# Inverse softmax sums in the attention phases: a narrow reciprocal followed by a broadcast copy, with the `rsum` semaphore counts adjusted

A Trainium2 kernel in raw Bass, reviewed for correctness before it was run.

## The reference

~~~python
import numpy as np
import jax
import jax.numpy as jnp
def _softmax(x, axis=-1):
    return jax.nn.softmax(x, axis=axis)
def _gelu(x):
    return jax.nn.gelu(x, approximate=True)
def _silu(x):
    return jax.nn.silu(x)
def _sigmoid(x):
    return jax.nn.sigmoid(x)
def _layernorm(x, axis=-1, eps=1e-05):
    m = jnp.mean(x, axis=axis, keepdims=True)
    v = jnp.var(x, axis=axis, keepdims=True)
    return (x - m) / jnp.sqrt(v + eps)
def _scatter_add(tgt, idx, src, axis=0):
    return tgt.at[idx].add(src)
def _segment_sum(src, seg, n):
    return jax.ops.segment_sum(src, seg, n)
kernel_name = 'mk_xattn_seq_d2_seqx_r4_68965a'
def setup_inputs(seed: int=0):
    np.random.seed(seed)
    _w = jnp.asarray
    def _rec_inputs():
        import jax
        import jax.numpy as jnp
        _rk = jax.random.key(seed)
        x = -0.000929 + 1 * jax.random.normal(jax.random.fold_in(_rk, 1), (8, 256, 256), jnp.float32)
        _lenS = 256 - jax.random.randint(jax.random.fold_in(_rk, 7), (8,), 0, max(1, 256 // 4) + 1, jnp.int32)
        _lenS2 = 120 - jax.random.randint(jax.random.fold_in(_rk, 8), (8,), 0, max(1, 120 // 4) + 1, jnp.int32)
        _ctx_768P = jax.random.normal(jax.random.fold_in(_rk, 11), (8, 16, 192), jnp.float32)
        _ctx_768c = jax.random.dirichlet(jax.random.fold_in(_rk, 511), 0.3 * jnp.ones((16,), jnp.float32), (8, 120))
        _ctx_768t = jnp.einsum('bsk,bkd->bsd', _ctx_768c, _ctx_768P)
        _ctx_768t = _ctx_768t * jax.lax.rsqrt(jnp.mean(jnp.square(_ctx_768t)) + 1e-12) * 0.953939
        ctx_768 = -5.15168e-05 + 0.999825 * (_ctx_768t + 0.3 * jax.random.normal(jax.random.fold_in(_rk, 611), (8, 120, 192), jnp.float32))
        return (x, ctx_768)
    x, ctx_768 = _rec_inputs()
    def _L0_xattn_setup():
        import jax, jax.numpy as jnp
        import numpy as np
        LN_EPS = 1e-05
        def _ln(x, g, b):
            m = jnp.mean(x, axis=-1, keepdims=True)
            v = jnp.mean((x - m) ** 2, axis=-1, keepdims=True)
            return (x - m) / jnp.sqrt(v + LN_EPS) * g + b
        key = jax.random.key(seed)
        ks = jax.random.split(key, 8)
        B, N, S, D, T = (16, 64, 512, 256, 192)
        def xavier(k, shape):
            fan_in, fan_out = shape
            lim = (6.0 / (fan_in + fan_out)) ** 0.5
            return jax.random.uniform(k, shape, minval=-lim, maxval=lim, dtype=jnp.float32)
        return {'prev_states': jax.random.normal(ks[0], (B, N, D), dtype=jnp.float32), 'input_tokens': jax.random.normal(ks[1], (B, S, T), dtype=jnp.float32), 'W_proj': xavier(ks[2], (T, D)), 'b_proj': jnp.zeros((D,), jnp.float32), 'g_state': jnp.ones((D,), jnp.float32), 'beta_state': jnp.zeros((D,), jnp.float32), 'g_input': jnp.ones((D,), jnp.float32), 'beta_input': jnp.zeros((D,), jnp.float32), 'g_out': jnp.ones((D,), jnp.float32), 'beta_out': jnp.zeros((D,), jnp.float32), 'W_u': xavier(ks[3], (2 * D, D)), 'b_u': jnp.full((D,), -1.0, jnp.float32), 'W_r': xavier(ks[4], (2 * D, D)), 'b_r': jnp.zeros((D,), jnp.float32), 'W_n': xavier(ks[5], (2 * D, D)), 'b_n': jnp.zeros((D,), jnp.float32)}
    _L0_xattn_all = _L0_xattn_setup()
    _L0_xattn_in = {k: v for k, v in _L0_xattn_all.items() if k in ('W_proj', 'b_proj', 'g_state', 'beta_state', 'g_input', 'beta_input', 'g_out', 'beta_out', 'W_u', 'b_u', 'W_r', 'b_r', 'W_n', 'b_n')}
    del _L0_xattn_all
    def _L1_xattn_setup():
        import jax, jax.numpy as jnp
        import numpy as np
        EPS = 1e-05
        HEADS = 16
        D_HEAD = 64
        SCALE = D_HEAD ** (-0.5)
        def layernorm(x, g, b):
            m = jnp.mean(x, axis=-1, keepdims=True)
            v = jnp.var(x, axis=-1, keepdims=True)
            return (x - m) * jax.lax.rsqrt(v + EPS) * g + b
        def attention(x, ctx, Wq, Wk, Wv, Wo, bo):
            b, n, _ = x.shape
            m = ctx.shape[1]
            q = (x @ Wq).reshape(b, n, HEADS, D_HEAD)
            k = (ctx @ Wk).reshape(b, m, HEADS, D_HEAD)
            v = (ctx @ Wv).reshape(b, m, HEADS, D_HEAD)
            sim = jnp.einsum('bihd,bjhd->bhij', q, k) * SCALE
            attn = jax.nn.softmax(sim, axis=-1)
            out = jnp.einsum('bhij,bjhd->bihd', attn, v).reshape(b, n, HEADS * D_HEAD)
            return out @ Wo + bo
        key = jax.random.key(seed)
        ks = jax.random.split(key, 16)
        dim, ctx_dim, inner = (256, 192, HEADS * D_HEAD)
        ff_inner = 4 * dim
        s = lambda k, *sh: jax.random.normal(k, sh, jnp.float32) * 0.02
        return {'x': jax.random.normal(ks[0], (2, 512, dim), jnp.float32), 'context': jax.random.normal(ks[1], (2, 77, ctx_dim), jnp.float32), 'ln1_g': jnp.ones((dim,), jnp.float32), 'ln1_b': jnp.zeros((dim,), jnp.float32), 'a1_Wq': s(ks[2], dim, inner), 'a1_Wk': s(ks[3], dim, inner), 'a1_Wv': s(ks[4], dim, inner), 'a1_Wo': s(ks[5], inner, dim), 'a1_bo': jnp.zeros((dim,), jnp.float32), 'ln2_g': jnp.ones((dim,), jnp.float32), 'ln2_b': jnp.zeros((dim,), jnp.float32), 'a2_Wq': s(ks[6], dim, inner), 'a2_Wk': s(ks[7], ctx_dim, inner), 'a2_Wv': s(ks[8], ctx_dim, inner), 'a2_Wo': s(ks[9], inner, dim), 'a2_bo': jnp.zeros((dim,), jnp.float32), 'ln3_g': jnp.ones((dim,), jnp.float32), 'ln3_b': jnp.zeros((dim,), jnp.float32), 'ff_Wp': s(ks[10], dim, 2 * ff_inner), 'ff_bp': jnp.zeros((2 * ff_inner,), jnp.float32), 'ff_Wo': s(ks[11], ff_inner, dim), 'ff_bo': jnp.zeros((dim,), jnp.float32)}
    _L1_xattn_all = _L1_xattn_setup()
    _L1_xattn_in = {k: v for k, v in _L1_xattn_all.items() if k in ('ln1_g', 'ln1_b', 'a1_Wq', 'a1_Wk', 'a1_Wv', 'a1_Wo', 'a1_bo', 'ln2_g', 'ln2_b', 'a2_Wq', 'a2_Wk', 'a2_Wv', 'a2_Wo', 'a2_bo', 'ln3_g', 'ln3_b', 'ff_Wp', 'ff_bp', 'ff_Wo', 'ff_bo')}
    del _L1_xattn_all
    return {'x': x, 'ctx_768': ctx_768, 'L0_xattn_W_proj': _L0_xattn_in['W_proj'], 'L0_xattn_b_proj': _L0_xattn_in['b_proj'], 'L0_xattn_g_state': _L0_xattn_in['g_state'], 'L0_xattn_beta_state': _L0_xattn_in['beta_state'], 'L0_xattn_g_input': _L0_xattn_in['g_input'], 'L0_xattn_beta_input': _L0_xattn_in['beta_input'], 'L0_xattn_g_out': _L0_xattn_in['g_out'], 'L0_xattn_beta_out': _L0_xattn_in['beta_out'], 'L0_xattn_W_u': _L0_xattn_in['W_u'], 'L0_xattn_b_u': _L0_xattn_in['b_u'], 'L0_xattn_W_r': _L0_xattn_in['W_r'], 'L0_xattn_b_r': _L0_xattn_in['b_r'], 'L0_xattn_W_n': _L0_xattn_in['W_n'], 'L0_xattn_b_n': _L0_xattn_in['b_n'], 'L1_xattn_ln1_g': _L1_xattn_in['ln1_g'], 'L1_xattn_ln1_b': _L1_xattn_in['ln1_b'], 'L1_xattn_a1_Wq': _L1_xattn_in['a1_Wq'], 'L1_xattn_a1_Wk': _L1_xattn_in['a1_Wk'], 'L1_xattn_a1_Wv': _L1_xattn_in['a1_Wv'], 'L1_xattn_a1_Wo': _L1_xattn_in['a1_Wo'], 'L1_xattn_a1_bo': _L1_xattn_in['a1_bo'], 'L1_xattn_ln2_g': _L1_xattn_in['ln2_g'], 'L1_xattn_ln2_b': _L1_xattn_in['ln2_b'], 'L1_xattn_a2_Wq': _L1_xattn_in['a2_Wq'], 'L1_xattn_a2_Wk': _L1_xattn_in['a2_Wk'], 'L1_xattn_a2_Wv': _L1_xattn_in['a2_Wv'], 'L1_xattn_a2_Wo': _L1_xattn_in['a2_Wo'], 'L1_xattn_a2_bo': _L1_xattn_in['a2_bo'], 'L1_xattn_ln3_g': _L1_xattn_in['ln3_g'], 'L1_xattn_ln3_b': _L1_xattn_in['ln3_b'], 'L1_xattn_ff_Wp': _L1_xattn_in['ff_Wp'], 'L1_xattn_ff_bp': _L1_xattn_in['ff_bp'], 'L1_xattn_ff_Wo': _L1_xattn_in['ff_Wo'], 'L1_xattn_ff_bo': _L1_xattn_in['ff_bo']}
def reference(x, ctx_768, L0_xattn_W_proj, L0_xattn_b_proj, L0_xattn_g_state, L0_xattn_beta_state, L0_xattn_g_input, L0_xattn_beta_input, L0_xattn_g_out, L0_xattn_beta_out, L0_xattn_W_u, L0_xattn_b_u, L0_xattn_W_r, L0_xattn_b_r, L0_xattn_W_n, L0_xattn_b_n, L1_xattn_ln1_g, L1_xattn_ln1_b, L1_xattn_a1_Wq, L1_xattn_a1_Wk, L1_xattn_a1_Wv, L1_xattn_a1_Wo, L1_xattn_a1_bo, L1_xattn_ln2_g, L1_xattn_ln2_b, L1_xattn_a2_Wq, L1_xattn_a2_Wk, L1_xattn_a2_Wv, L1_xattn_a2_Wo, L1_xattn_a2_bo, L1_xattn_ln3_g, L1_xattn_ln3_b, L1_xattn_ff_Wp, L1_xattn_ff_bp, L1_xattn_ff_Wo, L1_xattn_ff_bo):
    import jax
    import jax.numpy as jnp
    def _L0_xattn_ref(prev_states, input_tokens, W_proj, b_proj, g_state, beta_state, g_input, beta_input, g_out, beta_out, W_u, b_u, W_r, b_r, W_n, b_n):
        import jax, jax.numpy as jnp
        import numpy as np
        LN_EPS = 1e-05
        def _ln(x, g, b):
            m = jnp.mean(x, axis=-1, keepdims=True)
            v = jnp.mean((x - m) ** 2, axis=-1, keepdims=True)
            return (x - m) / jnp.sqrt(v + LN_EPS) * g + b
        D = prev_states.shape[-1]
        tok = input_tokens @ W_proj + b_proj
        scores = jnp.einsum('bnd,bsd->bns', prev_states, tok) / jnp.sqrt(jnp.float32(D))
        attn = jax.nn.softmax(scores, axis=-1)
        routed = jnp.einsum('bns,bsd->bnd', attn, tok)
        ps_n = _ln(prev_states, g_state, beta_state)
        in_n = _ln(routed, g_input, beta_input)
        concat = jnp.concatenate([ps_n, in_n], axis=-1)
        u = jax.nn.sigmoid(concat @ W_u + b_u)
        r = jax.nn.sigmoid(concat @ W_r + b_r)
        reset_in = jnp.concatenate([r * ps_n, in_n], axis=-1)
        cand = jnp.tanh(reset_in @ W_n + b_n)
        new_state = (1.0 - u) * prev_states + u * cand
        return _ln(new_state, g_out, beta_out)
    def _L1_xattn_ref(x, context, ln1_g, ln1_b, a1_Wq, a1_Wk, a1_Wv, a1_Wo, a1_bo, ln2_g, ln2_b, a2_Wq, a2_Wk, a2_Wv, a2_Wo, a2_bo, ln3_g, ln3_b, ff_Wp, ff_bp, ff_Wo, ff_bo):
        import jax, jax.numpy as jnp
        import numpy as np
        EPS = 1e-05
        HEADS = 16
        D_HEAD = 64
        SCALE = D_HEAD ** (-0.5)
        def layernorm(x, g, b):
            m = jnp.mean(x, axis=-1, keepdims=True)
            v = jnp.var(x, axis=-1, keepdims=True)
            return (x - m) * jax.lax.rsqrt(v + EPS) * g + b
        def attention(x, ctx, Wq, Wk, Wv, Wo, bo):
            b, n, _ = x.shape
            m = ctx.shape[1]
            q = (x @ Wq).reshape(b, n, HEADS, D_HEAD)
            k = (ctx @ Wk).reshape(b, m, HEADS, D_HEAD)
            v = (ctx @ Wv).reshape(b, m, HEADS, D_HEAD)
            sim = jnp.einsum('bihd,bjhd->bhij', q, k) * SCALE
            attn = jax.nn.softmax(sim, axis=-1)
            out = jnp.einsum('bhij,bjhd->bihd', attn, v).reshape(b, n, HEADS * D_HEAD)
            return out @ Wo + bo
        h = layernorm(x, ln1_g, ln1_b)
        x = attention(h, h, a1_Wq, a1_Wk, a1_Wv, a1_Wo, a1_bo) + x
        h = layernorm(x, ln2_g, ln2_b)
        x = attention(h, context, a2_Wq, a2_Wk, a2_Wv, a2_Wo, a2_bo) + x
        h = layernorm(x, ln3_g, ln3_b)
        p = h @ ff_Wp + ff_bp
        u, gate = jnp.split(p, 2, axis=-1)
        ff = u * jax.nn.gelu(gate, approximate=False) @ ff_Wo + ff_bo
        return ff + x
    x = _L0_xattn_ref(x, ctx_768, L0_xattn_W_proj, L0_xattn_b_proj, L0_xattn_g_state, L0_xattn_beta_state, L0_xattn_g_input, L0_xattn_beta_input, L0_xattn_g_out, L0_xattn_beta_out, L0_xattn_W_u, L0_xattn_b_u, L0_xattn_W_r, L0_xattn_b_r, L0_xattn_W_n, L0_xattn_b_n)
    x = _L1_xattn_ref(x, ctx_768, L1_xattn_ln1_g, L1_xattn_ln1_b, L1_xattn_a1_Wq, L1_xattn_a1_Wk, L1_xattn_a1_Wv, L1_xattn_a1_Wo, L1_xattn_a1_bo, L1_xattn_ln2_g, L1_xattn_ln2_b, L1_xattn_a2_Wq, L1_xattn_a2_Wk, L1_xattn_a2_Wv, L1_xattn_a2_Wo, L1_xattn_a2_bo, L1_xattn_ln3_g, L1_xattn_ln3_b, L1_xattn_ff_Wp, L1_xattn_ff_bp, L1_xattn_ff_Wo, L1_xattn_ff_bo)
    return x
_drawn_inputs = setup_inputs
def setup_inputs(seed=0):
    import zlib
    import numpy as np
    out = dict(_drawn_inputs(seed))
    spreads = {'L0_xattn_b_proj': (0.0, 0.1),
     'L0_xattn_g_state': (1.0, 0.2),
     'L0_xattn_beta_state': (0.0, 0.277),
     'L0_xattn_g_input': (1.0, 0.2),
     'L0_xattn_beta_input': (0.0, 0.1),
     'L0_xattn_g_out': (1.0, 0.2),
     'L0_xattn_beta_out': (0.0, 0.1),
     'L0_xattn_b_u': (-1.0, 0.2),
     'L0_xattn_b_r': (0.0, 0.8),
     'L0_xattn_b_n': (0.0, 0.1),
     'L1_xattn_ln1_g': (1.0, 0.6),
     'L1_xattn_ln1_b': (0.0, 0.399),
     'L1_xattn_a1_bo': (0.0, 0.1),
     'L1_xattn_ln2_g': (1.0, 0.6),
     'L1_xattn_ln2_b': (0.0, 0.8),
     'L1_xattn_a2_bo': (0.0, 0.1),
     'L1_xattn_ln3_g': (1.0, 0.6),
     'L1_xattn_ln3_b': (0.0, 0.8),
     'L1_xattn_ff_bp': (0.0, 0.508),
     'L1_xattn_ff_bo': (0.0, 0.1)}
    factors = {'L1_xattn_a1_Wq': 8.0, 'L1_xattn_a1_Wk': 8.0, 'L1_xattn_a2_Wq': 8.0, 'L1_xattn_a2_Wk': 8.0}
    for name, (base, spread) in spreads.items():
        noise = np.random.default_rng([zlib.crc32(name.encode()), seed]).standard_normal(out[name].shape)
        drawn = base * np.exp(spread * noise) if base else spread * noise
        out[name] = jnp.asarray(drawn.astype(out[name].dtype))
    for name, factor in factors.items():
        out[name] = (out[name] * factor).astype(out[name].dtype)
    return out
~~~

## The kernel before

This version passed the check below.

Parts that the change does not touch are left out, as marked.

~~~python
from collections import namedtuple
from contextlib import ExitStack
import concourse.bass as bass
from concourse import mybir
F32 = mybir.dt.float32
F32R = mybir.dt.float32r
ALU = mybir.AluOpType
ACT = mybir.ActivationFunctionType
AX = mybir.AxisListType
B, S, D = 8, 256, 256
SC, DC = 120, 192
HEADS, DH = 16, 64
PAIRS = HEADS // 2
FF = 1024
KT = D // 128
NT = S // 128
EPS = 1e-5
L0B = 2
L0T = L0B * NT
CH = 1024
STAGES = 4
VW = 3 * DH
PCOLS = ["L0_xattn_g_state", "L0_xattn_beta_state", "L0_xattn_g_input", "L0_xattn_beta_input",
# ... lines 24 to 26 left out
NPC = KT * len(PCOLS) + 2 * FF // 128
ROWS = ["L0_xattn_b_proj", "L0_xattn_g_out", "L0_xattn_beta_out", "L1_xattn_a1_bo", "L1_xattn_a2_bo", "L1_xattn_ff_bo"]
WSETS = [["L0_xattn_W_proj", "L0_xattn_W_r", "L0_xattn_W_u", "L0_xattn_W_n"],
# ... lines 30 to 32 left out
KTILES = {"L0_xattn_W_proj": 2, "L0_xattn_W_r": 4, "L0_xattn_W_u": 4, "L0_xattn_W_n": 4,
# ... lines 34 to 36 left out
NCOL = {w: D if w.startswith("L0") or w.endswith("Wo") else 2 * FF if w.endswith("Wp") else HEADS * DH for w in KTILES}
WIDTH = {w: KTILES[w] * NCOL[w] for w in KTILES}
WCHUNKS = [-(-sum(WIDTH[w] for w in ws) // CH) for ws in WSETS]
QCHUNKS = KT * HEADS * DH // CH
SPLITS = [(0, c) for c in range(4)] + [(1, c) for c in (4, 5, 6, 7, 0, 1, 2, 3)] + [(2, c) for c in range(8)] \
    + [(3, c) for c in range(6)]
EARLY = 8
AT_A1, AT_A2, AT_A2_WO, AT_FF = 12, 18, 20, 26
CHUNK_AT = [sum(WCHUNKS[:ph]) + c for ph, c in SPLITS]
Phase = namedtuple("Phase", "n sem cols gamma beta bias wo")
def build(nc, x, ctx_p, weights, params, rows, ident_in, x1_dram, x2_dram, x3_dram, out):
    es = ExitStack()
    with es:
        def sb(name, shape, dt=F32, where=es):
            return where.enter_context(nc.sbuf_tensor(name, shape, dt))
        def sem(name):
            return es.enter_context(nc.semaphore(name))
        WH = sb("w_hi", [128, 8 * CH], F32R)
        WL = sb("w_lo", [128, 8 * CH], F32R)
        stage = sb("w_stage", [128, STAGES, CH])
        pp = sb("params_pp", [128, NPC])
        rb = sb("rows_bc", [128, len(ROWS), D])
        ident = sb("ident", [128, 128])
        neg_half = sb("neg_half", [128, L0T])
        ones = sb("ones", [128, S])
        half_b = sb("half_b", [128, 2 * KT])
        mv = sb("mean_var", [128, L0T, 2])
        mv2 = sb("mean_var2", [128, L0T, 2])
        st6 = sb("bn6", [128, L0T, 6])
        rstd = sb("rstd", [128, L0T])
        rstd2 = sb("rstd2", [128, L0T])
        def pcol(name, kt):
            i = KT * PCOLS.index(name) + kt
            return pp[:, i:i + 1]
        def row(name):
            return rb[:, ROWS.index(name), :]
        with ExitStack() as l0:
            x0 = sb("l0_x", [128, L0T, D], where=l0)
            c0 = sb("l0_ctx", [SC, L0B, D], where=l0)
            xTf = sb("l0_xT", [128, KT, L0T * 128], where=l0)
            xTh = sb("l0_xT_hi", [128, KT, L0T * 128], F32R, where=l0)
            xTl = sb("l0_xT_lo", [128, KT, L0T * 128], F32R, where=l0)
            cTh = sb("l0_cT_hi", [128, KT, L0B * SC], F32R, where=l0)
            cTl = sb("l0_cT_lo", [128, KT, L0B * SC], F32R, where=l0)
            tTh = sb("l0_tokT_hi", [128, KT, L0B * SC], F32R, where=l0)
            tTl = sb("l0_tokT_lo", [128, KT, L0B * SC], F32R, where=l0)
            tkf = sb("l0_tok", [SC, L0B, D], where=l0)
            tkh = sb("l0_tok_hi", [SC, L0B, D], F32R, where=l0)
            tkl = sb("l0_tok_lo", [SC, L0B, D], F32R, where=l0)
            nm0 = sb("l0_negmax", [128, L0T], where=l0)
            nms0 = sb("l0_negmax_scaled", [128, L0T], where=l0)
            sum0 = sb("l0_sum", [128, L0T], where=l0)
            rs0 = sb("l0_rsum", [128, L0T], where=l0)
            p0 = sb("l0_p", [128, L0T, SC], where=l0)
            pTh0 = sb("l0_pT_hi", [SC, L0T * 128], F32R, where=l0)
            pTl0 = sb("l0_pT_lo", [SC, L0T * 128], F32R, where=l0)
            rt = sb("l0_routed", [128, L0T, D], where=l0)
            xh0 = sb("l0_xhat", [128, L0T, D], where=l0)
            psf = sb("l0_psT", [128, KT, L0T * 128], where=l0)
            psh = sb("l0_psT_hi", [128, KT, L0T * 128], F32R, where=l0)
            psl = sb("l0_psT_lo", [128, KT, L0T * 128], F32R, where=l0)
            inf = sb("l0_inT", [128, KT, L0T * 128], where=l0)
            inh = sb("l0_inT_hi", [128, KT, L0T * 128], F32R, where=l0)
            inl = sb("l0_inT_lo", [128, KT, L0T * 128], F32R, where=l0)
            tr = sb("l0_tanh_r", [128, KT, L0T * 128], where=l0)
            rph = sb("l0_rps_hi", [128, KT, L0T * 128], F32R, where=l0)
            rpl = sb("l0_rps_lo", [128, KT, L0T * 128], F32R, where=l0)
            tu = sb("l0_tanh_u", [128, KT, L0T * 128], where=l0)
            cand = sb("l0_cand", [128, KT, L0T * 128], where=l0)
        with ExitStack() as l1:
            xin = sb("x_in", [128, NT, D], where=l1)
            xhat = sb("xhat", [128, NT, D], where=l1)
            xb = sb("x_plus_bias", [128, NT, D], where=l1)
            hf = sb("hT", [128, KT, S], where=l1)
            hh = sb("hT_hi", [128, KT, S], F32R, where=l1)
            hl = sb("hT_lo", [128, KT, S], F32R, where=l1)
            xo = sb("x_out", [128, NT, D], where=l1)
            with ExitStack() as att:
                qkh = sb("qkT_hi", [128, PAIRS, 2, S], F32R, where=att)
                qkl = sb("qkT_lo", [128, PAIRS, 2, S], F32R, where=att)
                vh = sb("v_hi", [128, NT, PAIRS * VW], F32R, where=att)
                vl = sb("v_lo", [128, NT, PAIRS * VW], F32R, where=att)
                p = sb("p", [128, 2, 2, NT * S], where=att)
                pTh = sb("pT_hi", [128, 2, 2, NT * S], F32R, where=att)
                pTl = sb("pT_lo", [128, 2, 2, NT * S], F32R, where=att)
                negmax = sb("negmax", [128, 2, NT, 2], where=att)
                expsum = sb("expsum", [128, 2, NT, 2], where=att)
                rsw = sb("rsum_wide", [128, 2, NT, 2 * DH], where=att)
                rT = sb("rsumT", [128, S], where=att)
                of = sb("oT", [128, S], where=att)
                oh = sb("oT_hi", [128, PAIRS, S], F32R, where=att)
                ol = sb("oT_lo", [128, PAIRS, S], F32R, where=att)
                cin = sb("ctx_in", [SC, D], where=att)
                ch = sb("cT_hi", [128, KT, SC], F32R, where=att)
                cl = sb("cT_lo", [128, KT, SC], F32R, where=att)
            kdh = qkh[:, :, 1, 0:2 * SC]
            kdl = qkl[:, :, 1, 0:2 * SC]
            gl = p[:, 0, 0, :].rearrange("p (a n) -> p a n", a=2)
            fu = p[:, 0, 1, :].rearrange("p (a n) -> p a n", a=2)
            fh = qkh[:, :, 0, :]
            fl = qkl[:, :, 0, :]
        bank = [es.enter_context(nc.psum_tensor(f"bank{i}", [128, 512], F32)) for i in range(8)]
        consts_in = sem("consts_in")
        passed = sem("passed")
        neg_half_ready = sem("neg_half_ready")
        half_b_ready = sem("half_b_ready")
        zeros_ready = sem("zeros_ready")
        staged = [sem(f"weights_staged{i}") for i in range(STAGES)]
        w_hi_ready = sem("w_hi_ready")
        w_ready = sem("w_ready")
        z = {n: sem("l0_" + n) for n in (
            "in", "xT", "cT", "xT_full", "xT_hi", "xT_split", "cT_hi", "cT_split", "stats", "rstd", "xhat",
            "tokT", "tok", "tokT_hi", "tokT_split", "tok_full", "tok_hi", "tok_split", "scores", "negmax", "exp",
            "rsum", "pT", "pT_hi", "pT_split", "routed", "rt", "rstats", "rrstd", "rhat", "psT", "ps_full", "ps_hi",
            "ps_split", "inT", "in_full", "in_hi", "in_split", "gate_r", "tanh_r", "rps", "rps_hi", "rps_split",
            "gate_u", "tanh_u", "gate_n", "cand", "new", "new_step", "new_tok", "ostats", "orstd", "ohat", "out",
            "stored")}
        def phase_sems(tag, names):
            return {n: sem(f"{tag}_{n}") for n in names}
        LN = ("in", "xb", "stats", "rstd", "xhat", "hT", "h_full", "h_hi", "h_split", "out", "stored")
        AT = LN + ("qk", "qk_hi", "qk_lo", "v", "v_hi", "v_lo", "scores", "negmax", "exp", "rsum", "pT", "pT_hi",
                   "pT_lo", "rT", "rT_copied", "o", "o_norm", "o_hi", "o_lo", "wo", "c_in", "cT", "cT_hi", "cT_lo")
        a1 = phase_sems("a1", AT)
        a2 = phase_sems("a2", AT)
        f3 = phase_sems("ff", LN + ("up", "gelu", "glu", "f_hi", "f_lo", "down"))
        NI = B // L0B
        A1 = Phase(1, a1, S, "L1_xattn_ln1_g", "L1_xattn_ln1_b", "L1_xattn_a1_bo", "L1_xattn_a1_Wo")
        A2 = Phase(2, a2, SC, "L1_xattn_ln2_g", "L1_xattn_ln2_b", "L1_xattn_a2_bo", "L1_xattn_a2_Wo")
        FFN = Phase(3, f3, 0, "L1_xattn_ln3_g", "L1_xattn_ln3_b", "L1_xattn_ff_bo", "L1_xattn_ff_Wo")
        def wcols(phase, name, kt, lo_col, n):
            base = 0
            for w in WSETS[phase]:
                if w == name:
                    break
                base += WIDTH[w]
            a = base + kt * NCOL[name] + lo_col
            return WH[:, a:a + n], WL[:, a:a + n]
        def load_weights(sp, first, last):
            for n in range(first, last):
                if n >= STAGES:
                    sp.wait_ge(w_ready, n - STAGES + 1)
                sp.dma_start(stage[:, n % STAGES, :], weights[CHUNK_AT[n]]).then_inc(staged[n % STAGES], 16)
        def weights_hi(act, n):
            phase, c = SPLITS[n]
            act.wait_ge(staged[n % STAGES], 16 * (n // STAGES + 1))
            src, dst = stage[:, n % STAGES, :], WH[:, c * CH:(c + 1) * CH]
            if phase in (1, 2) and c < QCHUNKS:
                nc.scalar.mul(dst, src, DH ** -0.5).then_inc(w_hi_ready, 1)
            else:
                nc.scalar.copy(dst, src).then_inc(w_hi_ready, 1)
        def weights_lo(dve, n):
            phase, c = SPLITS[n]
            dve.wait_ge(staged[n % STAGES], 16 * (n // STAGES + 1))
            dve.wait_ge(w_hi_ready, n + 1)
            src, dst = stage[:, n % STAGES, :], WL[:, c * CH:(c + 1) * CH]
            hi = WH[:, c * CH:(c + 1) * CH].bitcast(F32)
            if phase in (1, 2) and c < QCHUNKS:
                nc.vector.scalar_tensor_tensor(out=dst, in0=src, scalar=DH ** -0.5, in1=hi,
                                               op0=ALU.mult, op1=ALU.subtract).then_inc(w_ready, 1)
            else:
# ... lines 197 to 204 left out
        def k_src(c, e):
            return bank[2 + c][e * DH:(e + 1) * DH, 0:4 * SC].rearrange("p (g n) -> p g n", g=4)
        def k_dst(buf, c, e):
            return buf[e * DH:(e + 1) * DH, 4 * c:4 * c + 4, e * SC:(e + 1) * SC]
        def q_src(c):
            return bank[(0, 1, 4, 5)[c]][:, :].rearrange("p (g n) -> p g n", g=2)
# ... lines 211 to 297 left out
        def _(pool):
# ... lines 299 to 309 left out
            def add_bias(ph, it, prev):
# ... lines 311 to 313 left out
                nc.gpsimd.tensor_tensor(xb[:, :, :], xin[:, :, :],
                                        row(ph.bias).unsqueeze(1).broadcast_to([128, NT, D]),
                                        ALU.add).then_inc(ph.sem["xb"], 1)
            def prepare(ph, it):
# ... lines 318 to 347 left out
        def _(act):
# ... lines 349 to 406 left out
            def softmax_pair(ph, it, g):
                a, cols = ph.sem, ph.cols
                for e in range(2):
                    per = 2 if cols == S else 1
                    act.wait_ge(a["negmax"], (it * PAIRS + g) * per + min(e + 1, per))
                    for t in range(NT):
                        last = nc.scalar.activation(p[:, g % 2, e, t * cols:(t + 1) * cols],
                                                    scores_at(cols, g, e, t), ACT.Exp,
                                                    bias=negmax[:, g % 2, t, e:e + 1],
                                                    accum_out=expsum[:, g % 2, t, e:e + 1])
                    last.then_inc(a["exp"], 1)
            def round_pT(ph, it, g):
# ... lines 419 to 502 left out
        def _(dve):
# ... lines 504 to 520 left out
            with dve.Fori(0, NI) as it:
# ... lines 522 to 541 left out
                nc.vector.tensor_tensor(tkf[:, :, :], bank[4][0:SC, :].rearrange("p (b n) -> p b n", b=L0B),
                                        row("L0_xattn_b_proj")[0:SC].unsqueeze(1).broadcast_to([SC, L0B, D]),
                                        ALU.add).then_inc(z["tok_full"], 1)
                dve.wait_ge(z["psT"], it + 1)
# ... lines 546 to 557 left out
                dve.wait_ge(z["exp"], it + 1)
                nc.vector.reciprocal(rs0[:, :], sum0[:, :]).then_inc(z["rsum"], 1)
                dve.wait_ge(z["pT_hi"], it + 1)
                nc.vector.tensor_tensor(pTl0[:, :], bank[6][0:SC, :], pTh0[:, :].bitcast(F32),
                                        ALU.subtract).then_inc(z["pT_split"], 1)
                dve.wait_ge(z["ps_hi"], it + 1)
                nc.vector.tensor_tensor(psl[:, :, :], psf[:, :, :], psh[:, :, :].bitcast(F32),
                                        ALU.subtract).then_inc(z["ps_split"], 1)
                dve.wait_ge(z["rsum"], it + 1)
                dve.wait_ge(z["routed"], it + 1)
                for t in range(L0T):
# ... lines 569 to 583 left out
                    dve.wait_ge(z["tanh_r"], it * KT + m + 1)
                    nc.vector.scalar_tensor_tensor(out=tr[:, m, :], in0=tr[:, m, :], scalar=1.0, in1=psf[:, m, :],
                                                   op0=ALU.add, op1=ALU.mult).then_inc(z["rps"], 1)
                for m in range(KT):
                    dve.wait_ge(z["rps_hi"], it * KT + m + 1)
                    nc.vector.scalar_tensor_tensor(out=rpl[:, m, :], in0=tr[:, m, :], scalar=0.5,
                                                   in1=rph[:, m, :].bitcast(F32), op0=ALU.mult,
                                                   op1=ALU.subtract).then_inc(z["rps_split"], 1)
                for m in range(KT):
                    dve.wait_ge(z["cand"], it * KT + m + 1)
                    nc.vector.tensor_tensor(cand[:, m, :], cand[:, m, :], xTf[:, m, :], ALU.subtract
                                            ).then_inc(z["new_step"], 1)
                for m in range(KT):
                    dve.wait_ge(z["tanh_u"], it * KT + m + 1)
                    dve.wait_ge(z["new_step"], it * 4 + m + 1)
                    nc.vector.scalar_tensor_tensor(out=cand[:, m, :], in0=tu[:, m, :], scalar=1.0, in1=cand[:, m, :],
                                                   op0=ALU.add, op1=ALU.mult).then_inc(z["new_step"], 1)
                for m in range(KT):
                    dve.wait_ge(z["new_step"], it * 4 + 3 + m)
                    nc.vector.scalar_tensor_tensor(out=cand[:, m, :], in0=cand[:, m, :], scalar=0.5, in1=xTf[:, m, :],
                                                   op0=ALU.mult, op1=ALU.add).then_inc(z["new"], 1)
                dve.wait_ge(z["new_tok"], it + 1)
                new_at = lambda t: bank[3 + t // 2][:, t % 2 * D:(t % 2 + 1) * D]
                statistics(new_at, mv, L0T, z["ostats"], it * 3 * L0T)
                dve.wait_ge(z["orstd"], it + 1)
                normalise(lambda t: xh0[:, t, :], new_at, mv, rstd, L0T, z["ohat"])
                dve.wait_ge(z["ohat"], it * (L0T + 1) + L0T)
                nc.vector.tensor_tensor(xh0[:, :, :], xh0[:, :, :],
                                        row("L0_xattn_g_out").unsqueeze(1).broadcast_to([128, L0T, D]),
                                        ALU.mult).then_inc(z["ohat"], 1)
                dve.wait_ge(z["ohat"], (it + 1) * (L0T + 1))
                nc.vector.tensor_tensor(xh0[:, :, :], xh0[:, :, :],
                                        row("L0_xattn_beta_out").unsqueeze(1).broadcast_to([128, L0T, D]),
                                        ALU.add).then_inc(z["out"], 1)
            def prepare_stats(ph, it):
                dve.wait_ge(ph.sem["in"], 16 * (it + 1))
                statistics(lambda t: xin[:, t, :], mv, NT, ph.sem["stats"], it * 3 * NT)
            def prepare_xhat(ph, it):
                dve.wait_ge(ph.sem["rstd"], it + 1)
                normalise(lambda t: xhat[:, t, :], lambda t: xin[:, t, :], mv, rstd, NT, ph.sem["xhat"])
            def prepare_full(ph, it, bk):
                dve.wait_ge(ph.sem["hT"], it + 1)
                for kt in range(KT):
                    nc.vector.tensor_scalar(hf[:, kt, :], bank[bk][:, kt * S:(kt + 1) * S], pcol(ph.gamma, kt),
                                            pcol(ph.beta, kt), ALU.mult, ALU.add).then_inc(ph.sem["h_full"], 1)
            def prepare_lo(ph, it):
                dve.wait_ge(ph.sem["h_hi"], it + 1)
                nc.vector.tensor_tensor(hl[:, :, :], hf[:, :, :], hh[:, :, :].bitcast(F32),
                                        ALU.subtract).then_inc(ph.sem["h_split"], 1)
            def prepare_context(it):
                dve.wait_ge(a2["cT_hi"], it + 1)
                nc.vector.tensor_tensor(cl[:, :, :], c_src(), ch[:, :, :].bitcast(F32),
                                        ALU.subtract).then_inc(a2["cT_lo"], 1)
            def row_max(ph, it, g):
                a = ph.sem
                dve.wait_ge(a["scores"], it * PAIRS + g + 1)
                if ph.cols == S:
                    for e in range(2):
                        nc.vector.tensor_reduce(negmax[:, g % 2, :, e],
                                                bank[g % 2 * 2 + e][:, :].rearrange("p (t n) -> p t n", t=NT),
                                                AX.X, ALU.max, negate=True).then_inc(a["negmax"], 1)
                else:
                    nc.vector.tensor_reduce(
                        negmax[:, g % 2, :, :],
                        bank[g % 4][:, :].rearrange("p (t n) -> p t n", t=NT)[:, :, 0:2 * SC]
                        .rearrange("p t (e n) -> p t e n", e=2), AX.X, ALU.max, negate=True
                    ).then_inc(a["negmax"], 1)
            def inverse_sums(ph, it, g):
                dve.wait_ge(ph.sem["exp"], it * HEADS + 2 * g + 2)
                nc.vector.reciprocal(rsw[:, g % 2, :, :].rearrange("p t (e d) -> p (t e) d", e=2),
                                     expsum[:, g % 2, :, :].rearrange("p t e -> p (t e)").unsqueeze(2)
                                     .broadcast_to([128, NT * 2, DH])).then_inc(ph.sem["rsum"], 1)
            def pT_low(ph, it, g):
                r, n = (128, NT * S) if ph.cols == S else (SC, S)
                for e in range(2):
                    dve.wait_ge(ph.sem["pT_hi"], it * HEADS + 2 * g + e + 1)
                    nc.vector.tensor_tensor(pTl[0:r, g % 2, e, 0:n], bank[4 + e][0:r, 0:n],
                                            pTh[0:r, g % 2, e, 0:n].bitcast(F32),
                                            ALU.subtract).then_inc(ph.sem["pT_lo"], 1)
            def normalise_o(ph, it, g):
                dve.wait_ge(ph.sem["rT_copied"], it * PAIRS + g + 1)
                if g >= 1:
                    dve.wait_ge(ph.sem["o_lo"], it * PAIRS + g)
                nc.vector.tensor_tensor(of[:, :], bank[6][:, 0:S], rT[:, :], ALU.mult).then_inc(ph.sem["o_norm"], 1)
            def residual(ph, it, first):
                a = ph.sem
                dve.wait_ge(a["xb"], it + 1)
                dve.wait_ge(a["stored"], 16 * (it + 1))
                if first and ph is not A1:
                    dve.wait_ge((a1 if ph is A2 else a2)["stored"], 16 * (B + 1))
                if ph is FFN:
                    dve.wait_ge(a["down"], it + 1)
                else:
                    dve.wait_ge(a["wo"], (it + 1) * PAIRS)
                for t in range(NT):
                    last = nc.vector.tensor_tensor(xo[:, t, :], bank[7 - t][:, 0:D], xb[:, t, :], ALU.add)
                last.then_inc(a["out"], 1)
            def project(ph, it, prev):
                a = ph.sem
                if ph is A1:
                    for g in range(PAIRS):
                        dve.wait_ge(a["qk_hi"], it * PAIRS + g + 1)
                        nc.vector.tensor_tensor(qkl[:, g, :, :], bank[g % 4][:, :].rearrange("p (a n) -> p a n", a=2),
                                                qkh[:, g, :, :].bitcast(F32), ALU.subtract).then_inc(a["qk_lo"], 1)
                        if g == 1 and prev:
                            normalise_o(*prev[0:2], PAIRS - 1)
                else:
                    for c in range(2):
                        dve.wait_ge(a["qk_hi"], it * 6 + c + 1)
                        for e in range(2):
                            last = nc.vector.tensor_tensor(k_dst(kdl, c, e), k_src(c, e),
                                                           k_dst(kdh, c, e).bitcast(F32), ALU.subtract)
                        last.then_inc(a["qk_lo"], 1)
                        if c == 0:
                            normalise_o(*prev[0:2], PAIRS - 1)
                    for c in range(4):
                        dve.wait_ge(a["qk_hi"], it * 6 + 3 + c)
                        nc.vector.tensor_tensor(qkl[:, 2 * c:2 * c + 2, 0, :], q_src(c),
                                                qkh[:, 2 * c:2 * c + 2, 0, :].bitcast(F32),
                                                ALU.subtract).then_inc(a["qk_lo"], 1)
                row_max(ph, it, 0)
                if prev:
                    residual(*prev)
                nv, r = (4, 128) if ph is A1 else (2, SC)
                for c in range(nv):
                    dve.wait_ge(a["v_hi"], it * nv + c + 1)
                    nc.vector.tensor_tensor(v_dst(vl, r, c), v_src(r, c), v_dst(vh, r, c).bitcast(F32),
                                            ALU.subtract).then_inc(a["v_lo"], 1)
            def attention(ph, it, prev, nxt):
                project(ph, it, prev)
                if prev and prev[0] is A1 and ph is A2:
                    for n in (AT_A2, AT_A2 + 1):
                        weights_lo(dve, n)
                for s in range(1, PAIRS + 1):
                    if s < PAIRS:
                        row_max(ph, it, s)
                    inverse_sums(ph, it, s - 1)
                    pT_low(ph, it, s - 1)
                    if s >= 2:
                        normalise_o(ph, it, s - 2)
                    if nxt[0] is not ph and s <= 6:
# ... lines 725 to 768 left out
            for v_ in (vh, vl):
                for pr in range(PAIRS):
                    last = nc.vector.memset(v_[:, :, pr * VW + DH:pr * VW + 2 * DH].bitcast(F32), 0.0)
            last.then_inc(zeros_ready, 1)
            prepare_stats(A1, 0)
# ... lines 774 to 780 left out
            for k_ in (kdh, kdl):
                nc.vector.memset(k_[0:DH, :, SC:2 * SC].bitcast(F32), 0.0)
                last = nc.vector.memset(k_[DH:128, :, 0:SC].bitcast(F32), 0.0)
            last.then_inc(zeros_ready, 1)
            attention(A2, 0, (A1, B - 1, False), (A2, 1))
# ... lines 786 to 793 left out
        def _(pe):
# ... lines 795 to 856 left out
                    for kt in range(KT):
                        last = nc.tensor.transpose(bank[3 + kt][:, t * 128:(t + 1) * 128],
                                                   rt[:, t, kt * 128:(kt + 1) * 128], ident[:, :])
                last.then_inc(z["inT"], 1)
                pe.wait_ge(z["ps_split"], it + 1)
                pe.wait_ge(z["in_split"], it + 1)
                def gate(dst, name, m, state_h, state_l):
                    terms = [(wcols(0, name, 2 + kt, m * 128, 128), (inh[:, kt, :], inl[:, kt, :])) for kt in range(KT)]
                    terms += [(wcols(0, name, kt, m * 128, 128), (state_h[:, kt, :], state_l[:, kt, :]))
                              for kt in range(KT)]
                    return product(dst, terms)
                for m in range(KT):
                    gate(bank[5 + m][:, :], "L0_xattn_W_r", m, psh, psl).then_inc(z["gate_r"], 1)
                for m in range(KT):
                    gate(bank[(7 + m) % 8][:, :], "L0_xattn_W_u", m, psh, psl).then_inc(z["gate_u"], 1)
                pe.wait_ge(z["rps_split"], KT * (it + 1))
                for m in range(KT):
                    gate(bank[1 + m][:, :], "L0_xattn_W_n", m, rph, rpl).then_inc(z["gate_n"], 1)
                pe.wait_ge(z["new"], KT * (it + 1))
                for t in range(L0T):
                    for kt in range(KT):
                        last = nc.tensor.transpose(bank[3 + t // 2][:, t % 2 * D + kt * 128:t % 2 * D + (kt + 1) * 128],
                                                   cand[:, kt, t * 128:(t + 1) * 128], ident[:, :])
                last.then_inc(z["new_tok"], 1)
            def prepare(ph, it, bk):
                pe.wait_ge(ph.sem["xhat"], NT * (it + 1))
                for t in range(NT):
                    for kt in range(KT):
                        last = nc.tensor.transpose(bank[bk][:, kt * S + t * 128:kt * S + (t + 1) * 128],
                                                   xhat[:, t, kt * 128:(kt + 1) * 128], ident[:, :])
                last.then_inc(ph.sem["hT"], 1)
            def prepare_context(it):
                pe.wait_ge(a2["c_in"], 16 * (it + 1))
                for kt in range(KT):
                    last = nc.tensor.transpose(bank[7][:, kt * 256:kt * 256 + SC], cin[:, kt * 128:(kt + 1) * 128],
                                               ident[0:SC, 0:SC])
                last.then_inc(a2["cT"], 1)
            def scores(ph, it, g):
                if g >= 2:
                    pe.wait_ge(ph.sem["exp"], it * HEADS + 2 * (g - 1))
                for t in range(NT):
                    tt = slice(t * 128, (t + 1) * 128)
                    if ph.cols == S:
                        for n, (lhs, rhs) in enumerate(((qkh, qkh), (qkh, qkl), (qkl, qkh))):
                            for e in range(2):
                                pr = slice(e * DH, (e + 1) * DH)
                                last = nc.tensor.matmul(bank[g % 2 * 2 + e][:, t * S:(t + 1) * S],
                                                        lhs[pr, g, 0, tt], rhs[pr, g, 1, :],
                                                        start=(n == 0), stop=(n == 2))
                    else:
                        last = product(bank[g % 4][:, t * S:t * S + 2 * SC],
                                       [((qkh[:, g, 0, tt], qkl[:, g, 0, tt]), (kdh[:, g, :], kdl[:, g, :]))])
                last.then_inc(ph.sem["scores"], 1)
            def transpose_p(ph, it, g):
                cols = ph.cols
                for e in range(2):
                    pe.wait_ge(ph.sem["exp"], it * HEADS + 2 * g + e + 1)
                    if g >= 1:
                        pe.wait_ge(ph.sem["pT_lo"], it * HEADS + 2 * g + e - 1)
                    for t in range(NT):
                        for j in range(NT if cols == S else 1):
                            n = min(cols, 128)
                            last = nc.tensor.transpose(bank[4 + e][0:n, j * S + t * 128:j * S + (t + 1) * 128],
                                                       p[:, g % 2, e, t * cols + j * 128:t * cols + j * 128 + n],
                                                       ident[:, :])
                    last.then_inc(ph.sem["pT"], 1)
            def weighted_values(ph, it, g):
                cols, a = ph.cols, ph.sem
                r = min(cols, 128)
                pe.wait_ge(a["rsum"], it * PAIRS + g + 1)
                if g >= 1:
                    pe.wait_ge(a["o_norm"], it * PAIRS + g)
                for t in range(NT):
                    nc.tensor.transpose(bank[6][:, S + t * 128:S + (t + 1) * 128], rsw[:, g % 2, t, :], ident[:, :])
                terms = []
                for e in range(2):
                    for j in range(NT if cols == S else 1):
                        vc = slice(g * VW + e * DH, g * VW + e * DH + 128)
                        pc = slice(j * S, (j + 1) * S)
                        terms.append(((vh[0:r, j, vc], vl[0:r, j, vc]), (pTh[0:r, g % 2, e, pc], pTl[0:r, g % 2, e, pc])))
                pe.wait_ge(a["pT_lo"], it * HEADS + 2 * g + 2)
                product(bank[6][:, 0:S], terms).then_inc(a["o"], 1)
            def project_out(ph, it):
                for g in range(PAIRS):
                    pe.wait_ge(ph.sem["o_lo"], it * PAIRS + g + 1)
                    if g == 0:
                        pe.wait_ge(ph.sem["o_norm"], (it + 1) * PAIRS)
                    for t in range(NT):
                        tt = slice(t * 128, (t + 1) * 128)
                        wh, wl = wcols(ph.n, ph.wo, g, 0, D)
                        dst = bank[7 - t][:, 0:D]
                        nc.tensor.matmul(dst, oh[:, g, tt], wh, start=(g == 0), stop=False)
                        nc.tensor.matmul(dst, oh[:, g, tt], wl, start=False, stop=False)
                        last = nc.tensor.matmul(dst, ol[:, g, tt], wh, start=False, stop=(g == PAIRS - 1))
                    last.then_inc(ph.sem["wo"], 1)
            def project_self(it, prev):
                pe.wait_ge(a1["h_split"], it + 1)
                h = [(hh[:, kt, :], hl[:, kt, :]) for kt in range(KT)]
                for g in range(PAIRS):
                    if g >= 4:
                        pe.wait_ge(a1["qk_lo"], it * PAIRS + g - 3)
                    for i, w in enumerate(("L1_xattn_a1_Wq", "L1_xattn_a1_Wk")):
                        last = product(bank[g % 4][:, i * S:(i + 1) * S],
                                       [(wcols(1, w, kt, g * 128, 128), h[kt]) for kt in range(KT)])
                    last.then_inc(a1["qk"], 1)
                    if g == 1 and prev:
                        weighted_values(*prev, PAIRS - 1)
                pe.wait_ge(a1["qk_lo"], it * PAIRS + 6)
                scores(A1, it, 0)
                if prev:
                    project_out(*prev)
                for c in range(4):
                    if c == 2:
                        pe.wait_ge(a1["qk_lo"], (it + 1) * PAIRS)
                    tt = slice(c // 2 * 128, (c // 2 + 1) * 128)
                    product(bank[(4, 5, 2, 3)[c]][:, :],
                            [((hh[:, kt, tt], hl[:, kt, tt]), wcols(1, "L1_xattn_a1_Wv", kt, c % 2 * 512, 512))
                             for kt in range(KT)]).then_inc(a1["v"], 1)
                pe.wait_ge(a1["v_lo"], (it + 1) * 4)
            def project_cross(it, prev):
                pe.wait_ge(a2["cT_lo"], it + 1)
                cT = [(ch[:, kt, :], cl[:, kt, :]) for kt in range(KT)]
                for c in range(2):
                    for g in range(4):
                        last = product(bank[2 + c][:, g * SC:(g + 1) * SC],
                                       [(wcols(2, "L1_xattn_a2_Wk", kt, (4 * c + g) * 128, 128), cT[kt])
                                        for kt in range(KT)])
                    last.then_inc(a2["qk"], 1)
                    if c == 0:
                        weighted_values(*prev, PAIRS - 1)
                pe.wait_ge(a2["h_split"], it + 1)
                for c in range(4):
                    for g in range(2):
                        last = product(bank[(0, 1, 4, 5)[c]][:, g * S:(g + 1) * S],
                                       [(wcols(2, "L1_xattn_a2_Wq", kt, (2 * c + g) * 128, 128),
                                         (hh[:, kt, :], hl[:, kt, :])) for kt in range(KT)])
                    last.then_inc(a2["qk"], 1)
                pe.wait_ge(a2["qk_lo"], it * 6 + 3)
                scores(A2, it, 0)
# ... lines 996 to 1074 left out
def kernel(**inputs):
# ... lines 1076 to 1107 left out
    aps = [nc.dram_tensor(n, v.shape, _mybir.dt.float32, kind="ExternalInput").ap() for n, v in arrays.items()]
    mid = [nc.dram_tensor(f"x{i}_dram", (B, S, D), _mybir.dt.float32, kind="Internal").ap() for i in (1, 2, 3)]
    out = nc.dram_tensor("out_0_dram", (B, S, D), _mybir.dt.float32, kind="ExternalOutput").ap()
# ... lines 1111 to 1113 left out
~~~

## The change

The attention phases need 1/expsum repeated over the 64 head columns, so that TensorE can transpose it into the layout that normalises the output. Earlier, one VectorE reciprocal ran over a broadcast view and computed each inverse 64 times. This version takes the reciprocal of the four distinct sums per partition into a small buffer `rs`, then widens it into `rsw` with `tensor_copy`. `rsum` now counts two steps per head pair: VectorE waits for the first before copying, and TensorE waits for both.

~~~diff
--- before.py
+++ after.py
@@ -120,8 +120,9 @@
                 pTh = sb("pT_hi", [128, 2, 2, NT * S], F32R, where=att)
                 pTl = sb("pT_lo", [128, 2, 2, NT * S], F32R, where=att)
                 negmax = sb("negmax", [128, 2, NT, 2], where=att)
                 expsum = sb("expsum", [128, 2, NT, 2], where=att)
+                rs = sb("rsum", [128, NT * 2], where=att)
                 rsw = sb("rsum_wide", [128, 2, NT, 2 * DH], where=att)
                 rT = sb("rsumT", [128, S], where=att)
                 of = sb("oT", [128, S], where=att)
                 oh = sb("oT_hi", [128, PAIRS, S], F32R, where=att)
@@ -649,11 +650,14 @@
                         .rearrange("p t (e n) -> p t e n", e=2), AX.X, ALU.max, negate=True
                     ).then_inc(a["negmax"], 1)
             def inverse_sums(ph, it, g):
                 dve.wait_ge(ph.sem["exp"], it * HEADS + 2 * g + 2)
-                nc.vector.reciprocal(rsw[:, g % 2, :, :].rearrange("p t (e d) -> p (t e) d", e=2),
-                                     expsum[:, g % 2, :, :].rearrange("p t e -> p (t e)").unsqueeze(2)
-                                     .broadcast_to([128, NT * 2, DH])).then_inc(ph.sem["rsum"], 1)
+                nc.vector.reciprocal(rs[:, :], expsum[:, g % 2, :, :].rearrange("p t e -> p (t e)")
+                                     ).then_inc(ph.sem["rsum"], 1)
+                dve.wait_ge(ph.sem["rsum"], 2 * (it * PAIRS + g) + 1)
+                nc.vector.tensor_copy(rsw[:, g % 2, :, :].rearrange("p t (e d) -> p (t e) d", e=2),
+                                      rs[:, :].unsqueeze(2).broadcast_to([128, NT * 2, DH])
+                                      ).then_inc(ph.sem["rsum"], 1)
             def pT_low(ph, it, g):
                 r, n = (128, NT * S) if ph.cols == S else (SC, S)
                 for e in range(2):
                     dve.wait_ge(ph.sem["pT_hi"], it * HEADS + 2 * g + e + 1)
@@ -922,9 +926,9 @@
                     last.then_inc(ph.sem["pT"], 1)
             def weighted_values(ph, it, g):
                 cols, a = ph.cols, ph.sem
                 r = min(cols, 128)
-                pe.wait_ge(a["rsum"], it * PAIRS + g + 1)
+                pe.wait_ge(a["rsum"], 2 * (it * PAIRS + g + 1))
                 if g >= 1:
                     pe.wait_ge(a["o_norm"], it * PAIRS + g)
                 for t in range(NT):
                     nc.tensor.transpose(bank[6][:, S + t * 128:S + (t + 1) * 128], rsw[:, g % 2, t, :], ident[:, :])
~~~

## The check

The check is the build for the chip, then a run in the instruction-level simulator with its race detector on. The run must end, and the outputs must be finite and agree with the reference within bounds. The ways it can end:

A. it passes
B. a data race: two accesses to the same memory (SBUF, PSUM or DRAM) that nothing orders, a PSUM bank conflict among them
C. a semaphore race: a wait that different increments can meet, or an increment or clear that is not ordered with a wait and can change what the wait sees
D. deadlock or hang: instructions wait on each other for ever, whether the build finds the cycle, the simulator stops, or the run times out
E. NaN or inf turns up in an output or on the way
F. wrong values: finite, but they differ from the reference by more than the check allows
G. a read of memory that was never written or still holds another tile's data, or an access out of bounds
H. the build refuses the kernel: no space, an operand or instruction that the hardware rules do not allow, or a check of the builder such as low-precision accumulation
I. the chip stops the program with an error

## The review, before the run

**`rs`, reuse from pair to pair (least trusted).** `rs` is `[128, NT * 2]` with a single slot, while `rsw` and `expsum` alternate on `g % 2`. VectorE is both its only writer and its only reader.
- VectorE runs copy(g), `pT_low(g)`, `normalise_o(g-1)`, `row_max(g+2)`, then reciprocal(g+1), which overwrites `rs`.
- No visible wait in that stretch proves copy(g) complete. `exp` of pair g+1 depends on `negmax` of g+1, which VectorE issued before `inverse_sums(g)`. `rT_copied` in `normalise_o(g-1)` is one pair too old. `scores(g+2)` helps if TensorE runs `weighted_values(g)` before it, and that loop is not shown.
- What remains is a write after a read within one in-order engine. The Trainium skill's VectorE page says the next op does not start until the pipe has emptied, and its stale-data warning concerns a read after a write. Copy(g) has therefore consumed `rs` before reciprocal(g+1) writes it, with several VectorE instructions between them.
- A detector that demands a semaphore even here would report a race. The shown code neither confirms nor excludes that.

**`rs`, read after write.** The copy reads what the reciprocal just wrote on the same engine, which does need a wait. `dve.wait_ge(ph.sem["rsum"], 2 * (it * PAIRS + g) + 1)` supplies it. With k = it·8+g, 2k increments come from earlier pairs and the reciprocal makes 2k+1. For k=0 the wait is 1; for it=1, g=0 it is 17 after 16 earlier increments. Only this reciprocal can meet it.

**`rsum` towards TensorE.** `pe.wait_ge(a["rsum"], 2 * (it * PAIRS + g + 1))` needs 2k+2, which is the copy's increment. The reciprocal alone leaves 2k+1, so `rsw` cannot be read early. Pair 7 of an iteration waits for 2·(8it+8), which is met before the next iteration. `a1` and `a2` have separate semaphores. The final value is 128, which `exp` already reaches. All increments come from VectorE in order and nothing clears the semaphore. No other wait on this semaphore is visible.

**`rsw` reuse.** Copy(g+2) overwrites slot g%2. Before it, VectorE passes `normalise_o(g)`, whose `rT_copied` wait follows TensorE's transposes in `weighted_values(g)`. Across iterations, pair 0 follows `normalise_o(6)`, and pair 1 follows the `normalise_o(..., PAIRS - 1)` in `project`. This is as before.

**`expsum` reuse.** ScalarE rewrites slot g%2 for g+2 after `negmax(g+2)`, which VectorE issues after reciprocal(g). In-order completion is already relied on by the `last.then_inc` pattern. Safe.

**Deadlock.** The new VectorE wait depends only on the preceding VectorE instruction, so it adds no cross-engine edge. TensorE's wait is met once the copy ends.

**Shapes and initialisation.** `expsum[:, g%2]` flattens to [128, 4], and `rs` is [128, 4] and fully written. The source broadcasts to [128, 4, 64] and the destination is the same rearranged [128, 4, 64] view as before. The order (t e) matches on both sides. No uninitialised byte is read.

**Loop expressions.** A nested product of a loop register already appears as `(it * PAIRS + g) * per`, and a left factor as `NT * (it + 1)`.

**Space.** The persistent buffers take about 90.0 kB per partition (a few unshown parameter columns are estimated), layer-1 buffers 14.3 kB and attention buffers 105.4 kB. That makes about 209.7 kB against roughly 213.0 kB usable on the skill's SBUF page. Sixteen more bytes fit, even padded.

**Operands and numerics.** All operands are fp32 in SBUF, with one tensor input per instruction, so PSUM input limits and two-input quadrant rules do not arise. An fp32 copy preserves the reciprocal, so the values equal those of the passing version. The copy may enter a two-port mode and block GpSimd for a while, which affects only time.

Chances: A 0.83, B 0.10, C 0.02, D 0.01, E 0.005, F 0.01, G 0.01, H 0.01, I 0.005.

Forecast: A.

## The result

The version failed with a data race.

~~~text
RaceCondition: Single-core race (core 0)
WRITE(rsum) without proper synchronization with prior op READ(rsum) which is DVE instruction #381, but this WRITE is only synchronized with DVE instructions through #380.
Prior Instruction I-2146 : DVE TensorCopy wait:S[a1_rsum]>=1 out=[dt.float32@rsum_wide_set:[[512, 128], [1, 256]]] in=[dt.float32@rsum_set:[[4, 128], [1, 4], [0, 64]]]  update:S[a1_rsum]++1
Current Instruction I-2155 : DVE Reciprocal wait:S[a1_exp]>=4 out=[dt.float32@rsum_set:[[4, 128], [1, 4]]] in=[dt.float32@expsum_set+4:[[8, 128], [1, 4]]]  update:S[a1_rsum]++1
~~~

## The repair

A later version passed the same check. Against the failing version:

~~~diff
--- before.py
+++ after.py
@@ -115,19 +115,19 @@
                 qkh = sb("qkT_hi", [128, PAIRS, 2, S], F32R, where=att)
                 qkl = sb("qkT_lo", [128, PAIRS, 2, S], F32R, where=att)
                 vh = sb("v_hi", [128, NT, PAIRS * VW], F32R, where=att)
                 vl = sb("v_lo", [128, NT, PAIRS * VW], F32R, where=att)
                 p = sb("p", [128, 2, 2, NT * S], where=att)
                 pTh = sb("pT_hi", [128, 2, 2, NT * S], F32R, where=att)
                 pTl = sb("pT_lo", [128, 2, 2, NT * S], F32R, where=att)
                 negmax = sb("negmax", [128, 2, NT, 2], where=att)
                 expsum = sb("expsum", [128, 2, NT, 2], where=att)
-                rs = sb("rsum", [128, NT * 2], where=att)
+                rs = sb("rsum", [128, 2, NT * 2], where=att)
                 rsw = sb("rsum_wide", [128, 2, NT, 2 * DH], where=att)
                 rT = sb("rsumT", [128, S], where=att)
                 of = sb("oT", [128, S], where=att)
                 oh = sb("oT_hi", [128, PAIRS, S], F32R, where=att)
                 ol = sb("oT_lo", [128, PAIRS, S], F32R, where=att)
                 cin = sb("ctx_in", [SC, D], where=att)
                 ch = sb("cT_hi", [128, KT, SC], F32R, where=att)
                 cl = sb("cT_lo", [128, KT, SC], F32R, where=att)
             kdh = qkh[:, :, 1, 0:2 * SC]
@@ -645,23 +645,23 @@
                                                 AX.X, ALU.max, negate=True).then_inc(a["negmax"], 1)
                 else:
                     nc.vector.tensor_reduce(
                         negmax[:, g % 2, :, :],
                         bank[g % 4][:, :].rearrange("p (t n) -> p t n", t=NT)[:, :, 0:2 * SC]
                         .rearrange("p t (e n) -> p t e n", e=2), AX.X, ALU.max, negate=True
                     ).then_inc(a["negmax"], 1)
             def inverse_sums(ph, it, g):
                 dve.wait_ge(ph.sem["exp"], it * HEADS + 2 * g + 2)
-                nc.vector.reciprocal(rs[:, :], expsum[:, g % 2, :, :].rearrange("p t e -> p (t e)")
+                nc.vector.reciprocal(rs[:, g % 2, :], expsum[:, g % 2, :, :].rearrange("p t e -> p (t e)")
                                      ).then_inc(ph.sem["rsum"], 1)
                 dve.wait_ge(ph.sem["rsum"], 2 * (it * PAIRS + g) + 1)
                 nc.vector.tensor_copy(rsw[:, g % 2, :, :].rearrange("p t (e d) -> p (t e) d", e=2),
-                                      rs[:, :].unsqueeze(2).broadcast_to([128, NT * 2, DH])
+                                      rs[:, g % 2, :].unsqueeze(2).broadcast_to([128, NT * 2, DH])
                                       ).then_inc(ph.sem["rsum"], 1)
             def pT_low(ph, it, g):
                 r, n = (128, NT * S) if ph.cols == S else (SC, S)
                 for e in range(2):
                     dve.wait_ge(ph.sem["pT_hi"], it * HEADS + 2 * g + e + 1)
                     nc.vector.tensor_tensor(pTl[0:r, g % 2, e, 0:n], bank[4 + e][0:r, 0:n],
                                             pTh[0:r, g % 2, e, 0:n].bitcast(F32),
                                             ALU.subtract).then_inc(ph.sem["pT_lo"], 1)
             def normalise_o(ph, it, g):
~~~

## Which parts matter

Each of these was run through the same check:

- only the part of the repair at lines 124 to 124 (from `rs = sb("rsum", [128, NT * 2], where=att)`) of the failing version: was refused by the build ("AssertionError: reciprocal free size mismatch: AP[0] has 8 elements per partition, AP[1] has 4 elements per partition /   line 503, in build: @block.vector /   line 781, in _: attention(A1, 0, None, (A1, 1))")
- only the part of the repair at lines 654 to 654 (from `nc.vector.reciprocal(rs[:, :], expsum[:, g % 2, :, :].rearrange("p t e`) of the failing version: was refused by the build ("IndexError: too many indices for AP: access pattern is 2-dimensional, but 3 were indexed /   line 503, in build: @block.vector /   line 781, in _: attention(A1, 0, None, (A1, 1))")
- only the part of the repair at lines 658 to 658 (from `rs[:, :].unsqueeze(2).broadcast_to([128, NT * 2, DH])`) of the failing version: was refused by the build ("IndexError: too many indices for AP: access pattern is 2-dimensional, but 3 were indexed /   line 503, in build: @block.vector /   line 781, in _: attention(A1, 0, None, (A1, 1))")
- the repair without its part at lines 124 to 124 (from `rs = sb("rsum", [128, NT * 2], where=att)`) of the failing version: was refused by the build ("IndexError: too many indices for AP: access pattern is 2-dimensional, but 3 were indexed /   line 503, in build: @block.vector /   line 781, in _: attention(A1, 0, None, (A1, 1))")
- the repair without its part at lines 654 to 654 (from `nc.vector.reciprocal(rs[:, :], expsum[:, g % 2, :, :].rearrange("p t e`) of the failing version: was refused by the build ("AssertionError: reciprocal free size mismatch: AP[0] has 8 elements per partition, AP[1] has 4 elements per partition /   line 503, in build: @block.vector /   line 781, in _: attention(A1, 0, None, (A1, 1))")
- the repair without its part at lines 658 to 658 (from `rs[:, :].unsqueeze(2).broadcast_to([128, NT * 2, DH])`) of the failing version: was refused by the build ("ValueError: Cannot broadcast to fewer dimensions /   line 503, in build: @block.vector /   line 781, in _: attention(A1, 0, None, (A1, 1))")

## Why

**The fault.** `rs = sb("rsum", [128, NT * 2], where=att)` has one slot, and every head pair uses it. The reciprocal of pair g+1 overwrites the four values that the `tensor_copy` of pair g reads. Both run on VectorE, and for pairs 0 and 1 no wait between them shows that the copy has finished.

**The two instructions in the message.** Let k = it·8 + g.
- The prior TensorCopy waits for `S[a1_rsum]>=1`. The code waits for 2k+1, so k = 0: phase A1, iteration 0, pair 0.
- The current Reciprocal waits for `S[a1_exp]>=4`. The code waits for it·16 + 2g + 2, so it = 0 and g = 1. Its input `expsum_set+4` is slot 1, which agrees.

**What VectorE has observed by then.** In code order it issues `row_max(1)`, reciprocal(0), copy(0), `pT_low(0)`, `row_max(2)`, reciprocal(1). Lines left out of `attention` may add more.
- Copy(0)'s own wait proves reciprocal(0) done. That fits "only synchronized with DVE instructions through #380", with the copy as #381.
- `pT_low(0)` waits on `pT_hi`, which follows TensorE's transposes of pair 0. Those wait for `exp`, and for `pT_lo` only `if g >= 1`.
- `row_max(2)` waits on `scores`. `scores(2)` waits for the `exp` of pair 0.
- The `exp` of pair 1 waits on `negmax` from `row_max(1)`, issued before the copy.
- In this loop `normalise_o` runs only for `s >= 2`, after reciprocal(1), and the call in `project` needs a `prev`, which is `None` here.

None of these visible chains carries news of copy(0), and the message confirms that nothing hidden does. The copy's increment makes `rsum` 2, but VectorE next waits on `rsum` for 3, after reciprocal(1) has been issued.

**The repair.** `rs` gets two slots, and the reciprocal's output and the copy's input are both indexed by `g % 2`. The slot of pair g is now next written by reciprocal(g+2). Before that, VectorE has run `normalise_o(g)`. Its `rT_copied` wait stands behind `weighted_values(g)`, and TensorE enters that only after `pe.wait_ge(a["rsum"], 2 * (it * PAIRS + g + 1))`, which is the increment of copy(g). The ScalarE link to `rT_copied` is among the left-out lines, but reuse of `rsw` already rested on it.

Across iterations the same holds. Pair 0 follows `normalise_o` of pair 6, and pair 1 follows `normalise_o(*prev[0:2], PAIRS - 1)` in `project`. So the repair gives the reuse a real semaphore order and does not merely silence the detector.

**The partial runs.** Each part alone, and the repair without each part, was refused by the build for a shape or index mismatch. The three lines are one change of layout and cannot be ranked by these runs. The unchanged wait at `2 * (it * PAIRS + g) + 1` orders the copy's read after the reciprocal's write, a different hazard.

**Not settled.** Another candidate, not run, is to keep one slot and put `dve.wait_ge(ph.sem["rsum"], 2 * (it * PAIRS + g))` before the reciprocal. Nothing shown compares the cost of the two.

## On a chip

Nothing shown demonstrates harm on a chip. The Trainium skill's VectorE page measures stale data without a semaphore for a read after a write on one engine, not for a write after a read; for the reported pair the code also puts the two subtractions of `pT_low` and the next `row_max` between the copy and the overwrite, so the copy would very probably have read `rs` already. That is an inference and no guarantee, since the same page says an instruction that is not held may start before the earlier one has drained.

## The review in hindsight

The review found the right buffer, the right pair of instructions and the absence of a wait, and called it the place least to be trusted. It then gave B 0.10 and forecast A.

"What remains is a write after a read within one in-order engine" was right. The step that went wrong is the conclusion drawn from it, "Copy(g) has therefore consumed `rs` before reciprocal(g+1) writes it". That answers what a chip would probably do, while the check includes a race detector that wants an order proved by semaphores. Program order on one engine was assumed to be enough. The review itself noted that a detector might demand a semaphore, and left that suspicion open.

The skill page was also read too strongly. It calls the drain a start-to-start gap and not a visibility fence, and adds that an instruction that is not held starts earlier.

The code gave a hint before any run. `negmax`, `expsum` and `rsw`, three small per-pair buffers beside `rs`, alternate on `g % 2`, and `rs` does not. `of` also has one slot, but `normalise_o` waits on `o_lo` before rewriting it when `g >= 1`; `rs` had no such wait. The kernel also waits on VectorE's own semaphores between VectorE steps, as in `dve.wait_ge(z["new_step"], it * 4 + m + 1)`; those are reads after writes, but they show that program order alone was not relied on there.

## What to carry to other kernels

When a change puts a scratch buffer between two instructions of one engine, check both directions: the read after the write, and the next trip's write after this trip's read. Under this race detector, program order on VectorE does not order the second; some wait that VectorE itself passes must imply that the reader finished, or an explicit drain of VectorE must stand between the two. If that news comes back only through a chain that closes one trip later, consider a wait of its own or as many slots as that chain needs (two here), and trace which wait covers each slot's reuse, across iterations too.
